# Hand-synchronised two-stage GNN pipeline: rolled-loop bounds, sync-engine DMA order, score accumulation in PSUM and identity constants reworked after a deadlock

A Trainium2 kernel in raw Bass, reviewed for correctness before it was run.

## The reference

~~~python
import numpy as np
import jax
import jax.numpy as jnp
def _softmax(x, axis=-1):
    return jax.nn.softmax(x, axis=axis)
def _gelu(x):
    return jax.nn.gelu(x, approximate=True)
def _silu(x):
    return jax.nn.silu(x)
def _sigmoid(x):
    return jax.nn.sigmoid(x)
def _layernorm(x, axis=-1, eps=1e-05):
    m = jnp.mean(x, axis=axis, keepdims=True)
    v = jnp.var(x, axis=axis, keepdims=True)
    return (x - m) / jnp.sqrt(v + eps)
def _scatter_add(tgt, idx, src, axis=0):
    return tgt.at[idx].add(src)
def _segment_sum(src, seg, n):
    return jax.ops.segment_sum(src, seg, n)
kernel_name = 'mk_adj_preln_d2_adj_r2_726514'
def setup_inputs(seed: int=0):
    np.random.seed(seed)
    _w = jnp.asarray
    def _rec_inputs():
        import jax
        import jax.numpy as jnp
        _gk = jax.random.key(seed)
        x = 7.22e-05 + 1 * jax.random.normal(jax.random.fold_in(_gk, 1), (128, 128, 256), jnp.float32)
        _w = (1.0 + jnp.arange(128, dtype=jnp.float32)) ** (-0.5)
        _w = _w / _w.mean()
        _pij = jnp.clip(0.03125 * _w[:, None] * _w[None, :], 0.0, 1.0)
        _a = jax.random.uniform(jax.random.fold_in(_gk, 2), (128, 128, 128)) < _pij
        adj = _a.astype(jnp.int32)
        return (x, adj)
    x, adj = _rec_inputs()
    def _L0_gnn_setup():
        import jax, jax.numpy as jnp
        import numpy as np
        ALPHA = 0.2
        NEG_INF = -1000000000.0
        key = jax.random.key(seed)
        k1, k2, k3, k4 = jax.random.split(key, 4)
        B, N, IN, OUT = (8, 1024, 256, 32)
        graph_input = jax.random.normal(k1, (B, N, IN), dtype=jnp.float32)
        adj = jax.random.randint(k2, (B, N, N), 0, 2, dtype=jnp.int32)
        W_fc = jax.random.normal(k3, (OUT, IN), dtype=jnp.float32) * (1.0 / np.sqrt(IN))
        W_attn = jax.random.normal(k4, (1, 2 * OUT), dtype=jnp.float32) * (1.0 / np.sqrt(2 * OUT))
        return {'graph_input': graph_input, 'adj': adj, 'W_fc': W_fc, 'W_attn': W_attn}
    _L0_gnn_all = _L0_gnn_setup()
    _L0_gnn_in = {k: v for k, v in _L0_gnn_all.items() if k in ('W_fc', 'W_attn')}
    del _L0_gnn_all
    def _L1_gnn_setup():
        import jax, jax.numpy as jnp
        import numpy as np
        L = 3
        D = 256
        B, N = (8, 512)
        EPS = 1e-05
        def layernorm(x, gamma, beta):
            mu = jnp.mean(x, axis=-1, keepdims=True)
            var = jnp.var(x, axis=-1, keepdims=True)
            return (x - mu) * jax.lax.rsqrt(var + EPS) * gamma + beta
        key = jax.random.key(seed)
        ks = jax.random.split(key, 12)
        s = 1.0 / np.sqrt(D)
        node_features = jax.random.normal(ks[0], (B, N, D), dtype=jnp.float32)
        adjacency_matrix = jax.random.randint(ks[1], (B, N, N), 0, 2, dtype=jnp.int32)
        return {'node_features': node_features, 'adjacency_matrix': adjacency_matrix, 'attn_w': jax.random.normal(ks[2], (L, 2 * D), dtype=jnp.float32) * (1.0 / np.sqrt(2 * D)), 'attn_b': jax.random.normal(ks[3], (L,), dtype=jnp.float32) * 0.01, 'W1': jax.random.normal(ks[4], (L, D, 4 * D), dtype=jnp.float32) * s, 'b1': jnp.zeros((L, 4 * D), dtype=jnp.float32), 'W2': jax.random.normal(ks[5], (L, 4 * D, D), dtype=jnp.float32) * (1.0 / np.sqrt(4 * D)), 'b2': jnp.zeros((L, D), dtype=jnp.float32), 'g1': jnp.ones((L, D), dtype=jnp.float32), 'beta1': jnp.zeros((L, D), dtype=jnp.float32), 'g2': jnp.ones((L, D), dtype=jnp.float32), 'beta2': jnp.zeros((L, D), dtype=jnp.float32)}
    _L1_gnn_all = _L1_gnn_setup()
    _L1_gnn_in = {k: v for k, v in _L1_gnn_all.items() if k in ('attn_w', 'attn_b', 'W1', 'b1', 'W2', 'b2', 'g1', 'beta1', 'g2', 'beta2')}
    del _L1_gnn_all
    return {'x': x, 'adj': adj, 'L0_gnn_W_fc': _L0_gnn_in['W_fc'], 'L0_gnn_W_attn': _L0_gnn_in['W_attn'], 'L1_gnn_attn_w': _L1_gnn_in['attn_w'], 'L1_gnn_attn_b': _L1_gnn_in['attn_b'], 'L1_gnn_W1': _L1_gnn_in['W1'], 'L1_gnn_b1': _L1_gnn_in['b1'], 'L1_gnn_W2': _L1_gnn_in['W2'], 'L1_gnn_b2': _L1_gnn_in['b2'], 'L1_gnn_g1': _L1_gnn_in['g1'], 'L1_gnn_beta1': _L1_gnn_in['beta1'], 'L1_gnn_g2': _L1_gnn_in['g2'], 'L1_gnn_beta2': _L1_gnn_in['beta2']}
def reference(x, adj, L0_gnn_W_fc, L0_gnn_W_attn, L1_gnn_attn_w, L1_gnn_attn_b, L1_gnn_W1, L1_gnn_b1, L1_gnn_W2, L1_gnn_b2, L1_gnn_g1, L1_gnn_beta1, L1_gnn_g2, L1_gnn_beta2):
    import jax
    import jax.numpy as jnp
    def _L0_gnn_ref(graph_input, adj, W_fc, W_attn):
        import jax, jax.numpy as jnp
        import numpy as np
        ALPHA = 0.2
        NEG_INF = -1000000000.0
        h = jnp.einsum('bni,oi->bno', graph_input, W_fc)
        out_dim = W_fc.shape[0]
        a1 = W_attn[0, :out_dim]
        a2 = W_attn[0, out_dim:]
        f1 = jnp.einsum('bno,o->bn', h, a1)
        f2 = jnp.einsum('bno,o->bn', h, a2)
        scores = jax.nn.leaky_relu(f1[:, :, None] + f2[:, None, :], negative_slope=ALPHA)
        scores = jnp.where(adj == 0, NEG_INF, scores)
        attn = jax.nn.softmax(scores, axis=2)
        h_prime = jnp.einsum('bnm,bmi->bni', attn, graph_input)
        return jax.nn.elu(h_prime)
    def _L1_gnn_ref(node_features, adjacency_matrix, attn_w, attn_b, W1, b1, W2, b2, g1, beta1, g2, beta2):
        import jax, jax.numpy as jnp
        import numpy as np
        L = 3
        D = 256
        B, N = (8, 512)
        EPS = 1e-05
        def layernorm(x, gamma, beta):
            mu = jnp.mean(x, axis=-1, keepdims=True)
            var = jnp.var(x, axis=-1, keepdims=True)
            return (x - mu) * jax.lax.rsqrt(var + EPS) * gamma + beta
        n = adjacency_matrix.shape[-1]
        mask = adjacency_matrix.astype(jnp.float32) + jnp.eye(n, dtype=jnp.float32) > 0
        x = node_features
        d = x.shape[-1]
        for l in range(attn_w.shape[0]):
            si = x @ attn_w[l, :d]
            sj = x @ attn_w[l, d:]
            scores = si[:, :, None] + sj[:, None, :] + attn_b[l]
            scores = jnp.where(scores >= 0, scores, 0.2 * scores)
            scores = jnp.where(mask, scores, -jnp.inf)
            attn = jax.nn.softmax(scores, axis=-1)
            agg = jnp.einsum('bij,bjd->bid', attn, x)
            h = layernorm(x + agg, g1[l], beta1[l])
            ff = jax.nn.gelu(h @ W1[l] + b1[l], approximate=False) @ W2[l] + b2[l]
            x = layernorm(h + ff, g2[l], beta2[l])
        return x
    h = jnp.maximum(_layernorm(x, axis=-1), 0.0)
    x = x + _L0_gnn_ref(h, adj, L0_gnn_W_fc, L0_gnn_W_attn)
    h = jnp.maximum(_layernorm(x, axis=-1), 0.0)
    x = x + _L1_gnn_ref(h, adj, L1_gnn_attn_w, L1_gnn_attn_b, L1_gnn_W1, L1_gnn_b1, L1_gnn_W2, L1_gnn_b2, L1_gnn_g1, L1_gnn_beta1, L1_gnn_g2, L1_gnn_beta2)
    return x
_drawn_inputs = setup_inputs
def setup_inputs(seed=0):
    import zlib
    import numpy as np
    out = dict(_drawn_inputs(seed))
    spreads = {'L1_gnn_b1': (0.0, 0.1),
     'L1_gnn_b2': (0.0, 0.1),
     'L1_gnn_g1': (1.0, 0.2),
     'L1_gnn_beta1': (0.0, 0.1),
     'L1_gnn_g2': (1.0, 0.2),
     'L1_gnn_beta2': (0.0, 0.1)}
    factors = {'L1_gnn_attn_b': 64.0}
    for name, (base, spread) in spreads.items():
        noise = np.random.default_rng([zlib.crc32(name.encode()), seed]).standard_normal(out[name].shape)
        drawn = base * np.exp(spread * noise) if base else spread * noise
        out[name] = jnp.asarray(drawn.astype(out[name].dtype))
    for name, factor in factors.items():
        out[name] = (out[name] * factor).astype(out[name].dtype)
    return out
~~~

## The kernel before

This version deadlocked:

~~~text
DeadlockException: Deadlock detected!
simulate(): machine quiescent with 25 timeline(s) still parked — deadlock:
  core 0 I-10423: parked on SemWait { wait: SyncWait { sync_type: semaphore, id: 108, ant_name: Some("adj_in"), wait_mode: sem_ge_imm, wait_value: Some(64), wait_reg: None }, receive_overhead_ns: 8 }
  core 0 I-5479: parked on SemWait { wait: SyncWait { sync_type: semaphore, id: 123, ant_name: Some("et_ps"), wait_mode: sem_ge_imm, wait_value: Some(2), wait_reg: None }, receive_overhead_ns: 4 }
  core 0 I-562: parked on DeviceAcquire { device: Engine { engine: PE, component: WAIT_STAGE }, role: OTHER, parts: DeviceParts { mask: 65535, mode: 0 } }
  core 0 I-562: parked on SemWait { wait: SyncWait { sync_type: semaphore, id: 121, ant_name: Some("e_ready"), wait_mode: sem_ge_imm, wait_value: Some(2), wait_reg: None }, receive_overhead_ns: 29 }
  core 0 I-563: parked on DeviceAcquire { device: Engine { engine: PE, component: WAIT_STAGE }, role: OTHER, parts: DeviceParts { mask: 65535, mode: 0 } }
  core 0 I-564: parked on DeviceAcquire { device: Engine { engine: PE, component: WAIT_STAGE }, role: OTHER, parts: DeviceParts { mask: 65535, mode: 0 } }
  core 0 I-565: parked on DeviceAcquire { device: Engine { engine: PE, component: WAIT_STAGE }, role: OTHER, parts: DeviceParts { mask: 65535, mode: 0 } }
  core 0 I-567: parked on DeviceAcquire { device: Engine { engine: PE, component: WAIT_STAGE }, role: OTHER, parts: DeviceParts { mask: 65535, mode: 0 } }
[cut]
~~~

~~~python
from contextlib import ExitStack
import concourse.bass as bass
from concourse import mybir
ALU = mybir.AluOpType
ACT = mybir.ActivationFunctionType
AX = mybir.AxisListType.X
F32 = mybir.dt.float32
F32R = mybir.dt.float32r
BF16 = mybir.dt.bfloat16
I32 = mybir.dt.int32
P = 128
T = 4
EPS = 1e-5
SLOPE = 0.2
BIG = 2.0 ** 100
class Step:
    def __init__(self, s, off=0):
        self.s, self.off = s, off
    def nth(self, unit, per=1, j=None):
        return unit * per + (per if j is None else j) + self.off * per
def build(nc, x, adj, w_fc, w_attn0, attn_w, attn_b, w1, b1, w2, b2, g1, beta1, g2, beta2, out):
    B, N, D = x.shape
    L = w1.shape[0]
    F = w1.shape[2]
    O = w_fc.shape[0]
    K1 = D // P
    C = F // P
    G = B // T
    U = L * G
    assert N == P and K1 == 2 and C == 8
    x_u = x.rearrange("(g t) n d -> g n t d", t=T)
    adj_u = adj.rearrange("(g t) n m -> g n t m", t=T)
    out_u = out.rearrange("(g t) n d -> g n t d", t=T)
    y_u = nc.dram_tensor("y_scratch", (max(L - 1, 1) * G, P, T, D), F32, kind="Internal").ap()
    r_u = nc.dram_tensor("r_scratch", (G, P, T, D), F32, kind="Internal").ap()
    ctx = ExitStack()
    with ctx:
        def sb(name, shape, dt=F32):
            return ctx.enter_context(nc.sbuf_tensor(name, shape, dt))
        def sem(name):
            return ctx.enter_context(nc.semaphore(name))
        w1_hi = sb("w1_hi", [P, L, K1, F], F32R)
        w1_lo = sb("w1_lo", [P, L, K1, F], F32R)
        w2_hi = sb("w2_hi", [P, L, C, D], F32R)
        w2_lo = sb("w2_lo", [P, L, C, D], F32R)
        b1_eff = sb("b1_eff", [P, L, C])
        g1_row = sb("g1_row", [P, L, D])
        bb_row = sb("bb_row", [P, L, D])
        g2_row = sb("g2_row", [P, L, D])
        beta2_row = sb("beta2_row", [P, L, D])
        aw_row = sb("aw_row", [P, L, 2 * D])
        ab_col = sb("ab_col", [P, L])
        g1_col = sb("g1_col", [P, L, K1])
        beta1_col = sb("beta1_col", [P, L, K1])
        b1_col = sb("b1_col", [P, L, C])
        a_col = sb("a_col", [O, 2])
        v_row = sb("v_row", [P, 2, D])
        ident = sb("ident", [P, P])
        ident_b = sb("ident_b", [P, P], BF16)
        eye_i = sb("eye_i", [P, P], I32)
        neg_half = sb("neg_half", [P, T])
        spare = sb("spare", [P, 1])
        xb = [sb(f"xb{i}", [P, T, D]) for i in range(2)]
        hb = [sb(f"hb{i}", [P, T, D]) for i in range(2)]
        zt_hi = sb("zt_hi", [P, K1, T * P], F32R)
        zt_lo = sb("zt_lo", [P, K1, T * P], F32R)
        g_hi = sb("g_hi", [P, C, T * P], F32R)
        g_lo = sb("g_lo", [P, C, T * P], F32R)
        e1 = sb("e1", [P, T, P])
        e2 = sb("e2", [P, T, P])
        et = sb("et", [P, T, P])
        wfc = et[0:O, :, :].rearrange("p t m -> p (t m)")[:, 0:D]
        ub = sb("ub", [P, T, D])
        vb = sb("vb", [P, T, D])
        xo = sb("xo", [P, T, D])
        adj_i = sb("adj_i", [P, T, P], I32)
        m1 = [sb(f"m1_{i}", [P, T, P], BF16) for i in range(2)]
        dots = [sb(f"dots_{i}", [P, 2, T]) for i in range(2)]
        junk = sb("junk", [P, 2, D])
        small = sb("small", [P, 5, T])
        cc = sb("cc", [P, 2, T])
        rsum = sb("rsum", [P, T])
        rinv = sb("rinv", [P, T])
        st1 = sb("st1", [P, T, 6])
        mv1 = sb("mv1", [P, T, 2])
        ve1 = sb("ve1", [P, T])
        rs1 = sb("rs1", [P, T])
        st2 = sb("st2", [P, T, 6])
        mv2 = sb("mv2", [P, T, 2])
        ve2 = sb("ve2", [P, T])
        rs2 = sb("rs2", [P, T])
        xin = [sb(f"xin{i}", [P, T, D]) for i in range(2)]
        h0 = [sb(f"h0_{i}", [P, T, D]) for i in range(2)]
        elu_e = vb
        elu_r = sb("elu_r", [P, T, D])
        et0 = sb("et0", [P, T, P])
        m0 = sb("m0", [P, T, P], BF16)
        dots0 = sb("dots0", [P, 2, T])
        small0 = sb("small0", [P, 5, T])
        cc0 = sb("cc0", [P, 2, T])
        rsum0 = sb("rsum0", [P, T])
        rinv0 = sb("rinv0", [P, T])
        st3 = sb("st3", [P, T, 6])
        mv3 = sb("mv3", [P, T, 2])
        ve3 = sb("ve3", [P, T])
        rs3 = sb("rs3", [P, T])
        nm3 = sb("nm3", [P, T])
        st4 = sb("st4", [P, T, 6])
        mv4 = sb("mv4", [P, T, 2])
        ve4 = sb("ve4", [P, T])
        rs4 = sb("rs4", [P, T])
        nm4 = sb("nm4", [P, T])
        bank = [ctx.enter_context(nc.psum_tensor(f"bank{i}", [P, 512], F32)) for i in range(5)]
        ps_y = bank[3:5]
        ps_s = ctx.enter_context(nc.psum_tensor("ps_s", [P, T * P], F32))
        ps_u = [ctx.enter_context(nc.psum_tensor(f"ps_u{i}", [P, 512], F32)) for i in range(2)]
        const_in = sem("const_in")
        w_in = sem("w_in")
        zeroed = sem("zeroed")
        ident_ready = sem("ident_ready")
        b1_ps = sem("b1_ps")
        v_ps = sem("v_ps")
        pro = sem("pro")
        w_ready = sem("w_ready")
        adj_in = sem("adj_in")
        x_in = sem("x_in")
        y_out = sem("y_out")
        r_in = sem("r_in")
        xin_in = sem("xin_in")
        r_out = sem("r_out")
        masks_sum = sem("masks_sum")
        masks_ready = sem("masks_ready")
        dots_ready = sem("dots_ready")
        scores_ready = sem("scores_ready")
        max_steps = sem("max_steps")
        cc_ready = sem("cc_ready")
        e12_ready = sem("e12_ready")
        e_ready = sem("e_ready")
        rinv_ready = sem("rinv_ready")
        et_ps = sem("et_ps")
        et_ready = sem("et_ready")
        agg_done = sem("agg_done")
        u_done = sem("u_done")
        st1_ready = sem("st1_ready")
        mv1_ready = sem("mv1_ready")
        ve1_ready = sem("ve1_ready")
        rs1_ready = sem("rs1_ready")
        z_ready = sem("z_ready")
        h_scaled = sem("h_scaled")
        h_ready = sem("h_ready")
        zt_ps = sem("zt_ps")
        zt_hi_ready = sem("zt_hi_ready")
        zt_lo_ready = sem("zt_lo_ready")
        ff1_done = sem("ff1_done")
        g_hi_ready = sem("g_hi_ready")
        gelu_done = sem("gelu_done")
        g_lo_ready = sem("g_lo_ready")
        ff2_done = sem("ff2_done")
        v_done = sem("v_done")
        st2_ready = sem("st2_ready")
        mv2_ready = sem("mv2_ready")
        ve2_ready = sem("ve2_ready")
        rs2_ready = sem("rs2_ready")
        z2_ready = sem("z2_ready")
        xo_scaled = sem("xo_scaled")
        xo_shifted = sem("xo_shifted")
        xo_ready = sem("xo_ready")
        masks0_ready = sem("masks0_ready")
        dots0_ready = sem("dots0_ready")
        scores0_ready = sem("scores0_ready")
        max0_steps = sem("max0_steps")
        cc0_ready = sem("cc0_ready")
        e12_0_ready = sem("e12_0_ready")
        e0_ready = sem("e0_ready")
        rinv0_ready = sem("rinv0_ready")
        et0_ps = sem("et0_ps")
        et0_ready = sem("et0_ready")
        agg0_done = sem("agg0_done")
        elu_parts = sem("elu_parts")
        elu_sum = sem("elu_sum")
        x1_ready = sem("x1_ready")
        st3_ready = sem("st3_ready")
        mv3_ready = sem("mv3_ready")
        ve3_ready = sem("ve3_ready")
        rs3_ready = sem("rs3_ready")
        nm3_ready = sem("nm3_ready")
        x_made = sem("x_made")
        st4_ready = sem("st4_ready")
        mv4_ready = sem("mv4_ready")
        ve4_ready = sem("ve4_ready")
        rs4_ready = sem("rs4_ready")
        nm4_ready = sem("nm4_ready")
        h0_ready = sem("h0_ready")
        def live(u):
            return 0 <= u < U
        def first(u):
            return 0 <= u < G
        def pick(units, st, u):
            if isinstance(st.off, int):
                return units[u + st.off]
            return units[bass.ds(st.off + u, 1)].rearrange("o n t d -> (o n) t d")
        def steps(eng, body):
            s = -5
            while s <= U:
                lo = next((a for a in [1] + [l * G + 1 for l in range(1, L)] if a == s), None)
                if lo is None:
                    body(Step(s))
                    s += 1
                    continue
                n = (G - 6) // 2
                with eng.Fori(0, n) as i:
                    i = nc.s_assert_within(i, 0, n - 1, skip_runtime_bounds_check_because="the loop ends before n")
                    for j in range(2):
                        body(Step(s + j, i * 2))
                s += 2 * n
        block = ctx.enter_context(nc.Block())
        @block.sync
        def _(sp):
            def spread(v):
                return v.partition_broadcast(P)
            sp.dma_start(a_col[:, :], w_attn0.rearrange("o (h k) -> k (o h)", h=2),
                         allow_slow_non_contiguous=True).then_inc(const_in, 16)
            sp.dma_start(wfc, w_fc).then_inc(const_in, 16)
            sp.dma_start(beta1_col[:, :, :], beta1.rearrange("l (k p) -> p l k", p=P),
                         allow_slow_non_contiguous=True).then_inc(const_in, 16)
            sp.dma_start(g1_col[:, :, :], g1.rearrange("l (k p) -> p l k", p=P),
                         allow_slow_non_contiguous=True).then_inc(const_in, 16)
            sp.dma_start(b1_col[:, :, :], b1.rearrange("l (c p) -> p l c", p=P),
                         allow_slow_non_contiguous=True).then_inc(const_in, 16)
            sp.dma_start(g1_row[:, :, :], spread(g1)).then_inc(const_in, 16)
            sp.dma_start(bb_row[:, :, :], spread(beta1)).then_inc(const_in, 16)
            sp.dma_start(ub[:, 0:L, :], spread(b2)).then_inc(const_in, 16)
            sp.dma_start(g2_row[:, :, :], spread(g2)).then_inc(const_in, 16)
            sp.dma_start(beta2_row[:, :, :], spread(beta2)).then_inc(const_in, 16)
            sp.dma_start(aw_row[:, :, :], spread(attn_w)).then_inc(const_in, 16)
            sp.dma_start(ab_col[:, :], spread(attn_b)).then_inc(const_in, 16)
            for l in range(L):
                if l:
                    sp.wait_ge(w_ready, K1 * l)
                for k in range(K1):
                    sp.dma_start(xb[k].rearrange("p t d -> p (t d)"), w1[l, k * P:(k + 1) * P, :]).then_inc(w_in, 16)
                    half = C // 2
                    sp.dma_start(hb[k][:, :, :], w2[l].rearrange("(c p) d -> p c d", p=P)[
                        :, k * half:(k + 1) * half, :]).then_inc(w_in, 16)
            def body(st):
                s = st.s
                if first(s + 5):
                    if first(s + 3):
                        sp.wait_ge(x1_ready, st.nth(s + 3))
                    elif first(s + 4):
                        sp.wait_ge(st4_ready, st.nth(s + 4))
                    sp.dma_start(xin[s % 2 ^ 1][:, :, :], pick(x_u, st, s + 5)).then_inc(xin_in, 16)
                if live(s + 4):
                    if live(s + 3) and s + 3 >= 0:
                        sp.wait_ge(masks_ready, st.nth(s + 3))
                    sp.dma_start(adj_i[:, :, :], pick(adj_u, st, (s + 4) % G)).then_inc(adj_in, 16)
                if first(s + 3):
                    sp.wait_ge(x1_ready, st.nth(s + 3))
                    sp.dma_start(pick(r_u, st, s + 3), elu_r[:, :, :]).then_inc(r_out, 16)
                if live(s - 1):
                    sp.wait_ge(xo_ready, st.nth(s - 1))
                    dst = pick(out_u, st, s - 1 - (L - 1) * G) if s - 1 >= (L - 1) * G else pick(y_u, st, s - 1)
                    sp.dma_start(dst, xo[:, :, :]).then_inc(y_out, 16)
                if live(s + 3) and s + 3 >= G:
                    sp.wait_ge(u_done, st.nth(s + 1))
                    sp.dma_start(xb[(s + 3) % 2][:, :, :], pick(y_u, st, s + 3 - G)).then_inc(x_in, 16)
                if live(s) and s >= (L - 1) * G:
                    if s > (L - 1) * G:
                        sp.wait_ge(xo_ready, st.nth(s - 1))
                    else:
                        sp.wait_ge(r_out, 16 * G)
                    sp.dma_start(xin[0][:, :, :], pick(r_u, st, s - (L - 1) * G)).then_inc(r_in, 16)
            steps(sp, body)
            sp.wait_ge(y_out, 16 * U)
            sp.wait_ge(r_out, 16 * G)
        @block.tensor
        def _(pe):
            pe.wait_ge(const_in, 16 * 12)
            for j in range(2):
                mm = pe.matmul(ps_s[:, j * D:(j + 1) * D], a_col[:, j:j + 1].to_broadcast((O, P)), wfc,
                               start=True, stop=True)
            mm.then_inc(v_ps, 1)
            for l in range(L):
                pe.wait_ge(w_in, 16 * 4 * (l + 1))
                if l:
                    pe.wait_ge(w_ready, K1 * l)
                for c in range(C):
                    for k in range(K1):
                        mm = pe.matmul(ps_u[0][:, c:c + 1],
                                       xb[k].rearrange("p t d -> p (t d)")[:, c * P:(c + 1) * P],
                                       beta1_col[:, l, k:k + 1], start=(k == 0), stop=(k == K1 - 1))
                mm.then_inc(b1_ps, 1)
            pe.wait_ge(w_ready, K1 * L)
            pe.wait_ge(ident_ready, 2)
            def score_rows(mask, dot, done):
                pe.matmul(ps_s[:, :], ident_b[:, :], mask.rearrange("p t m -> p (t m)"), start=True, stop=True)
                for t in range(T):
                    mm = pe.matmul(ps_s[:, t * P:(t + 1) * P], dot[:, 1, t:t + 1].to_broadcast((P, P)), ident[:, :],
                                   is_transpose=True, start=False, stop=True, skip_group_check=True)
                mm.then_inc(done, 1)
            def turn_weights(done):
                for t in range(T):
                    mm = pe.transpose(ps_s[:, t * P:(t + 1) * P], e1[:, t, :], ident[:, :])
                mm.then_inc(done, 1)
            def aggregate(weights, rows, done):
                for t in range(T):
                    pe.matmul(ps_u[t // 2][:, t % 2 * D:(t % 2 + 1) * D], weights[:, t, :], rows[:, t, :],
                              start=True, stop=True).then_inc(done, 1)
            def body(st):
                s = st.s
                l = s // G
                def hidden(c):
                    if not live(s):
                        return
                    if c == 0:
                        pe.wait_ge(zt_hi_ready, st.nth(s))
                        pe.wait_ge(zt_lo_ready, st.nth(s))
                    if c in (3, 4) and live(s - 1):
                        pe.wait_ge(v_done, st.nth(s - 1, 2, c - 2))
                    if c >= 5:
                        pe.wait_ge(g_lo_ready, st.nth(s, C, c - 4))
                    n = 0
                    for k in range(K1):
                        for w, z in ((w1_hi, zt_hi), (w1_hi, zt_lo), (w1_lo, zt_hi)):
                            mm = pe.matmul(bank[c % 5][:, :], w[:, l, k, c * P:(c + 1) * P], z[:, k, :],
                                           start=(n == 0), stop=(n == 3 * K1 - 1))
                            n += 1
                    mm.then_inc(ff1_done, 1)
                def second(r):
                    if not live(s):
                        return
                    for c in range(C):
                        if r == 0:
                            pe.wait_ge(g_lo_ready, st.nth(s, C, max(c + 1, 4)))
                        if r == 2 and c == 0:
                            pe.wait_ge(g_lo_ready, st.nth(s, C))
                        y = ps_y[r // 2][:, r % 2 * D:(r % 2 + 1) * D]
                        for n, (g, w) in enumerate(((g_hi, w2_hi), (g_hi, w2_lo), (g_lo, w2_hi))):
                            mm = pe.matmul(y, g[:, c, r * P:(r + 1) * P], w[:, l, c, :],
                                           start=(c == 0 and n == 0), stop=(c == C - 1 and n == 2))
                    mm.then_inc(ff2_done, 1)
                def transpose_z():
                    if not live(s + 1):
                        return
                    pe.wait_ge(z_ready, st.nth(s + 1))
                    if first(s + 3):
                        pe.wait_ge(elu_parts, st.nth(s + 3))
                    for k in range(K1):
                        for t in range(T):
                            mm = pe.transpose(ps_u[k][:, t * P:(t + 1) * P], ub[:, t, k * P:(k + 1) * P], ident[:, :])
                    mm.then_inc(zt_ps, 1)
                if first(s + 3):
                    pe.wait_ge(e0_ready, st.nth(s + 3))
                    turn_weights(et0_ps)
                hidden(0)
                hidden(1)
                if live(s + 2):
                    pe.wait_ge(dots_ready, st.nth(s + 2, 2 * T))
                    pe.wait_ge(masks_ready, st.nth(s + 2))
                    if first(s + 3):
                        pe.wait_ge(et0_ready, st.nth(s + 3))
                    elif live(s + 1):
                        pe.wait_ge(et_ready, st.nth(s + 1))
                    score_rows(m1[s % 2][:, :, :], dots[s % 2], scores_ready)
                hidden(2)
                if live(s + 1):
                    pe.wait_ge(et_ready, st.nth(s + 1))
                    if live(s):
                        pe.wait_ge(zt_lo_ready, st.nth(s))
                    aggregate(et, xb[(s + 1) % 2], agg_done)
                hidden(3)
                hidden(4)
                hidden(5)
                if first(s + 3):
                    pe.wait_ge(et0_ready, st.nth(s + 3))
                    if live(s + 1):
                        pe.wait_ge(u_done, st.nth(s + 1))
                    aggregate(et0, h0[(s + 3) % 2], agg0_done)
                hidden(6)
                hidden(7)
                second(0)
                if not first(s + 3):
                    transpose_z()
                second(1)
                if live(s + 2):
                    pe.wait_ge(e_ready, st.nth(s + 2))
                    turn_weights(et_ps)
                second(2)
                if first(s + 3):
                    transpose_z()
                second(3)
                if first(s + 4):
                    pe.wait_ge(dots0_ready, st.nth(s + 4, 2 * T))
                    pe.wait_ge(masks0_ready, st.nth(s + 4))
                    if live(s + 2):
                        pe.wait_ge(et_ready, st.nth(s + 2))
                    elif first(s + 3):
                        pe.wait_ge(et0_ready, st.nth(s + 3))
                    score_rows(m0[:, :, :], dots0, scores0_ready)
            steps(pe, body)
        @block.scalar
        def _(act):
            act.wait_ge(w_ready, K1 * L)
            def exps(cols):
                for t in range(T):
                    src = ps_s[:, t * P:(t + 1) * P]
                    act.activation(e1[:, t, :], src, ACT.Exp, bias=cols[:, 0, t:t + 1])
                    a = act.activation(e2[:, t, :], src, ACT.Exp, bias=cols[:, 1, t:t + 1], scale=SLOPE)
                return a
            def norm_relu(dst, src, rs, nm):
                for t in range(T):
                    a = act.activation(dst[:, t, :], src[:, t, :], ACT.Relu, bias=nm[:, t:t + 1], scale=rs[:, t:t + 1])
                return a
            def body(st):
                s = st.s
                if first(s + 3):
                    act.wait_ge(et0_ps, st.nth(s + 3))
                    if first(s + 2):
                        act.wait_ge(agg0_done, st.nth(s + 2, T))
                    act.activation(et0.rearrange("p t m -> p (t m)"), ps_s[:, :], ACT.Copy).then_inc(et0_ready, 1)
                if live(s):
                    for c in range(C):
                        act.wait_ge(ff1_done, st.nth(s, C, c + 1))
                        bias = b1_eff[:, s // G, c:c + 1]
                        act.activation(g_hi[:, c, :], bank[c % 5][:, :], ACT.Gelu, bias=bias).then_inc(g_hi_ready, 1)
                        act.wait_ge(g_hi_ready, st.nth(s, C, c + 1))
                        act.activation(bank[c % 5][:, :], bank[c % 5][:, :], ACT.Gelu, bias=bias).then_inc(gelu_done, 1)
                if live(s + 2):
                    act.wait_ge(cc_ready, st.nth(s + 2))
                    exps(cc).then_inc(e12_ready, 1)
                if first(s + 3):
                    act.wait_ge(rinv0_ready, st.nth(s + 3))
                    if first(s + 2):
                        act.wait_ge(x1_ready, st.nth(s + 2))
                        act.wait_ge(r_out, 16 * st.nth(s + 2))
                        act.wait_ge(x_made, st.nth(s + 2))
                    if live(s - 1):
                        act.wait_ge(xo_scaled, st.nth(s - 1))
                    for t in range(T):
                        if t % 2 == 0:
                            act.wait_ge(agg0_done, st.nth(s + 3, T, t + 2))
                        src = ps_u[t // 2][:, t % 2 * D:(t % 2 + 1) * D]
                        act.activation(elu_e[:, t, :], src, ACT.Exp, scale=rinv0[:, t:t + 1])
                        a = act.activation(elu_r[:, t, :], src, ACT.Relu, scale=rinv0[:, t:t + 1])
                    a.then_inc(elu_parts, 1)
                if live(s + 1) and not first(s + 3):
                    transposed_high(st)
                if live(s + 2):
                    act.wait_ge(et_ps, st.nth(s + 2))
                    if live(s + 1):
                        act.wait_ge(agg_done, st.nth(s + 1, T))
                    act.activation(et.rearrange("p t m -> p (t m)"), ps_s[:, :], ACT.Copy).then_inc(et_ready, 1)
                if live(s + 1) and first(s + 3):
                    transposed_high(st)
                if first(s + 3):
                    act.wait_ge(nm3_ready, st.nth(s + 3))
                    if live(s + 1):
                        act.wait_ge(u_done, st.nth(s + 1))
                        act.wait_ge(agg_done, st.nth(s + 1, T))
                    norm_relu(xb[(s + 3) % 2], elu_r, rs3, nm3).then_inc(x_made, 1)
                if first(s + 4):
                    act.wait_ge(cc0_ready, st.nth(s + 4))
                    if live(s + 2):
                        act.wait_ge(et_ps, st.nth(s + 2))
                    exps(cc0).then_inc(e12_0_ready, 1)
                if first(s + 5):
                    act.wait_ge(nm4_ready, st.nth(s + 5))
                    if first(s + 3):
                        act.wait_ge(agg0_done, st.nth(s + 3, T))
                    norm_relu(h0[(s + 5) % 2], xin[(s + 5) % 2], rs4, nm4).then_inc(h0_ready, 1)
            def transposed_high(st):
                act.wait_ge(zt_ps, st.nth(st.s + 1))
                for k in range(K1):
                    a = act.activation(zt_hi[:, k, :], ps_u[k][:, :], ACT.Copy)
                a.then_inc(zt_hi_ready, 1)
            steps(act, body)
        @block.vector
        def _(dve):
            done = [0]
            def link(ins):
                done[0] += 1
                ins.then_inc(pro, 1)
                dve.wait_ge(pro, done[0])
            link(dve.memset(neg_half[:, :], -0.5))
            dve.wait_ge(const_in, 16 * 12)
            link(dve.tensor_tensor(bb_row[:, :, :], bb_row[:, :, :], ub[:, 0:L, :], ALU.add))
            dve.wait_ge(v_ps, 1)
            link(dve.tensor_copy(v_row.rearrange("p a d -> p (a d)"), ps_s[:, :]))
            for l in range(L):
                dve.wait_ge(w_in, 16 * 4 * (l + 1))
                dve.wait_ge(b1_ps, l + 1)
                link(dve.tensor_tensor(b1_eff[:, l, :], ps_u[0][:, 0:C], b1_col[:, l, :], ALU.add))
                half = C // 2
                for k in range(K1):
                    raw = xb[k].rearrange("p t d -> p (t d)")
                    link(dve.tensor_scalar(raw, raw, g1_col[:, l, k:k + 1], None, ALU.mult))
                    dve.tensor_copy(w1_hi[:, l, k, :], raw)
                    link(dve.tensor_copy(w2_hi[:, l, k * half:(k + 1) * half, :], hb[k][:, :, :]))
                    link(dve.tensor_tensor(w1_lo[:, l, k, :], raw, w1_hi[:, l, k, :].bitcast(F32), ALU.subtract))
                    dve.tensor_tensor(w2_lo[:, l, k * half:(k + 1) * half, :], hb[k][:, :, :],
                                      w2_hi[:, l, k * half:(k + 1) * half, :].bitcast(F32),
                                      ALU.subtract).then_inc(w_ready, 1)
            def branch_biases(st, u, sm, dot, cols, per_head, steps_sem, ready):
                dve.tensor_reduce(sm[:, 0, :], ps_s.rearrange("p (t m) -> p t m", t=T), AX, ALU.max)
                if per_head is None:
                    dve.tensor_copy(sm[:, 1, :], dot[:, 0, :]).then_inc(steps_sem, 1)
                else:
                    dve.tensor_scalar(sm[:, 1, :], dot[:, 0, :], per_head, None, ALU.add).then_inc(steps_sem, 1)
                dve.wait_ge(steps_sem, st.nth(u, 3, 1))
                dve.tensor_tensor(sm[:, 2, :], sm[:, 0, :], sm[:, 1, :], ALU.add).then_inc(steps_sem, 1)
                dve.wait_ge(steps_sem, st.nth(u, 3, 2))
                dve.scalar_tensor_tensor(out=sm[:, 3, :], in0=sm[:, 2, :], scalar=SLOPE, in1=sm[:, 2, :],
                                         op0=ALU.mult, op1=ALU.max).then_inc(steps_sem, 1)
                dve.wait_ge(steps_sem, st.nth(u, 3, 3))
                dve.tensor_tensor(cols[:, 0, :], sm[:, 1, :], sm[:, 3, :], ALU.subtract)
                dve.scalar_tensor_tensor(out=cols[:, 1, :], in0=sm[:, 1, :], scalar=SLOPE, in1=sm[:, 3, :],
                                         op0=ALU.mult, op1=ALU.subtract).then_inc(ready, 1)
            def weights(st, u, rs, ri, e12, e_done, r_done):
                dve.wait_ge(e12, st.nth(u))
                for t in range(T):
                    ins = dve.scalar_tensor_tensor(out=e1[:, t, :], in0=e1[:, t, :], scalar=1.0, in1=e2[:, t, :],
                                                   op0=ALU.mult, op1=ALU.max, accum_out=rs[:, t:t + 1])
                ins.then_inc(e_done, 1)
                dve.wait_ge(e_done, st.nth(u))
                dve.reciprocal(ri[:, :], rs[:, :]).then_inc(r_done, 1)
            def row_dots(st, u, dot, rows, vec, ready):
                for t in range(T):
                    for j in range(2):
                        if t:
                            dve.wait_ge(ready, st.nth(u, 2 * T, 2 * t + j - 1))
                        dve.tensor_tensor_reduce(junk[:, j, :], rows[:, t, :], vec(j), 1.0, 0.0,
                                                 ALU.mult, ALU.add, dot[:, j, t:t + 1]).then_inc(ready, 1)
            def statistics(rows, st_t, ready):
                for t in range(T):
                    ins = dve.bn_stats(st_t[:, t, :], rows[:, t, :])
                ins.then_inc(ready, 1)
            def variance(st, u, st_t, mv, ve, mv_ready, ve_ready):
                for t in range(T):
                    ins = dve.bn_aggr(mv[:, t, :], st_t[:, t, :])
                ins.then_inc(mv_ready, 1)
                dve.wait_ge(mv_ready, st.nth(u))
                dve.tensor_scalar(ve[:, :], mv[:, :, 1], EPS, None, ALU.add).then_inc(ve_ready, 1)
            def normalise(rows, mv, rs, ready):
                for t in range(T):
                    ins = dve.tensor_scalar(rows[:, t, :], rows[:, t, :], mv[:, t, 0:1], rs[:, t:t + 1],
                                            ALU.subtract, ALU.mult)
                ins.then_inc(ready, 1)
            def body(st):
                s = st.s
                def g_low(c):
                    if not live(s):
                        return
                    dve.wait_ge(gelu_done, st.nth(s, C, c + 1))
                    dve.tensor_tensor(g_lo[:, c, :], bank[c % 5][:, :], g_hi[:, c, :].bitcast(F32),
                                      ALU.subtract).then_inc(g_lo_ready, 1)
                if live(s - 1):
                    dve.wait_ge(h_ready, st.nth(s - 1))
                    if live(s - 2):
                        dve.wait_ge(xo_scaled, st.nth(s - 2))
                    for r in range(2):
                        dve.wait_ge(ff2_done, st.nth(s - 1, T, 2 * r + 2))
                        dve.tensor_tensor(vb[:, 2 * r:2 * r + 2, :], ps_y[r].rearrange("p (t d) -> p t d", d=D),
                                          hb[(s - 1) % 2][:, 2 * r:2 * r + 2, :], ALU.add).then_inc(v_done, 1)
                    dve.wait_ge(v_done, st.nth(s - 1, 2))
                    statistics(vb, st2, st2_ready)
                    dve.wait_ge(st2_ready, st.nth(s - 1))
                g_low(0)
                if live(s - 1):
                    variance(st, s - 1, st2, mv2, ve2, mv2_ready, ve2_ready)
                g_low(1)
                if live(s + 2):
                    dve.wait_ge(scores_ready, st.nth(s + 2))
                    if live(s + 1):
                        dve.wait_ge(e12_ready, st.nth(s + 1))
                    branch_biases(st, s + 2, small, dots[s % 2], cc, ab_col[:, (s + 2) // G:(s + 2) // G + 1],
                                  max_steps, cc_ready)
                g_low(2)
                if live(s - 1):
                    dve.wait_ge(rs2_ready, st.nth(s - 1))
                    normalise(vb, mv2, rs2, z2_ready)
                g_low(3)
                for half in range(2):
                    if live(s + 1):
                        if half == 0 and live(s):
                            dve.wait_ge(h_ready, st.nth(s))
                            dve.wait_ge(zt_ps, st.nth(s))
                        dve.wait_ge(agg_done, st.nth(s + 1, T, 2 * half + 2))
                        for t in range(2 * half, 2 * half + 2):
                            ins = dve.scalar_tensor_tensor(
                                out=ub[:, t, :], in0=ps_u[t // 2][:, t % 2 * D:(t % 2 + 1) * D],
                                scalar=rinv[:, t:t + 1], in1=xb[(s + 1) % 2][:, t, :], op0=ALU.mult, op1=ALU.add)
                        if half:
                            ins.then_inc(u_done, 1)
                    g_low(4 + half)
                if live(s + 1):
                    dve.wait_ge(u_done, st.nth(s + 1))
                    statistics(ub, st1, st1_ready)
                    dve.wait_ge(st1_ready, st.nth(s + 1))
                g_low(6)
                if live(s + 1):
                    variance(st, s + 1, st1, mv1, ve1, mv1_ready, ve1_ready)
                g_low(7)
                if live(s + 1):
                    dve.wait_ge(rs1_ready, st.nth(s + 1))
                    normalise(ub, mv1, rs1, z_ready)
                if live(s + 2):
                    weights(st, s + 2, rsum, rinv, e12_ready, e_ready, rinv_ready)
                if first(s + 3):
                    dve.wait_ge(elu_parts, st.nth(s + 3))
                    dve.scalar_tensor_tensor(out=elu_e.rearrange("p t d -> p (t d)"),
                                             in0=elu_e.rearrange("p t d -> p (t d)"), scalar=1.0,
                                             in1=elu_r.rearrange("p t d -> p (t d)"),
                                             op0=ALU.min, op1=ALU.add).then_inc(elu_sum, 1)
                    dve.wait_ge(elu_sum, st.nth(s + 3))
                    dve.scalar_tensor_tensor(out=elu_r.rearrange("p t d -> p (t d)"),
                                             in0=elu_e.rearrange("p t d -> p (t d)"), scalar=-1.0,
                                             in1=xin[(s + 3) % 2].rearrange("p t d -> p (t d)"),
                                             op0=ALU.add, op1=ALU.add).then_inc(x1_ready, 1)
                    dve.wait_ge(x1_ready, st.nth(s + 3))
                    statistics(elu_r, st3, st3_ready)
                    dve.wait_ge(st3_ready, st.nth(s + 3))
                if live(s + 1):
                    dve.wait_ge(zt_hi_ready, st.nth(s + 1))
                    for k in range(K1):
                        ins = dve.tensor_tensor(zt_lo[:, k, :], ps_u[k][:, :], zt_hi[:, k, :].bitcast(F32),
                                                ALU.subtract)
                    ins.then_inc(zt_lo_ready, 1)
                if first(s + 3):
                    variance(st, s + 3, st3, mv3, ve3, mv3_ready, ve3_ready)
                if first(s + 5):
                    dve.wait_ge(xin_in, 16 * st.nth(s + 5))
                    statistics(xin[(s + 5) % 2], st4, st4_ready)
                    dve.wait_ge(st4_ready, st.nth(s + 5))
                if first(s + 3):
                    dve.wait_ge(rs3_ready, st.nth(s + 3))
                    dve.scalar_tensor_tensor(out=nm3[:, :], in0=mv3[:, :, 0], scalar=-1.0, in1=rs3[:, :],
                                             op0=ALU.mult, op1=ALU.mult).then_inc(nm3_ready, 1)
                if first(s + 5):
                    variance(st, s + 5, st4, mv4, ve4, mv4_ready, ve4_ready)
                if first(s + 4):
                    dve.wait_ge(scores0_ready, st.nth(s + 4))
                    branch_biases(st, s + 4, small0, dots0, cc0, None, max0_steps, cc0_ready)
                if first(s + 5):
                    dve.wait_ge(rs4_ready, st.nth(s + 5))
                    dve.scalar_tensor_tensor(out=nm4[:, :], in0=mv4[:, :, 0], scalar=-1.0, in1=rs4[:, :],
                                             op0=ALU.mult, op1=ALU.mult).then_inc(nm4_ready, 1)
                if live(s + 3):
                    if s + 3 < G:
                        dve.wait_ge(x_made, st.nth(s + 3))
                    else:
                        dve.wait_ge(x_in, 16 * st.nth(s + 3 - G))
                    l3 = (s + 3) // G
                    row_dots(st, s + 3, dots[(s + 3) % 2], xb[(s + 3) % 2],
                             lambda j: aw_row[:, l3, j * D:(j + 1) * D], dots_ready)
                if first(s + 4):
                    weights(st, s + 4, rsum0, rinv0, e12_0_ready, e0_ready, rinv0_ready)
                if first(s + 5):
                    dve.wait_ge(h0_ready, st.nth(s + 5))
                    row_dots(st, s + 5, dots0, h0[(s + 5) % 2], lambda j: v_row[:, j, :], dots0_ready)
            steps(dve, body)
        @block.gpsimd
        def _(pool):
            pool.memset(ident[:, :], 0.0).then_inc(zeroed, 1)
            pool.memset(ident_b[:, :], 0.0).then_inc(zeroed, 1)
            pool.memset(eye_i[:, :], 0).then_inc(zeroed, 1)
            pool.wait_ge(zeroed, 3)
            for m, one in ((ident, 1.0), (ident_b, 1.0), (eye_i, 1)):
                pool.affine_select(out=m[:, :], in_=m[:, :], compare_op=ALU.not_equal, fill=one, base=0,
                                   pattern=[[-1, P]], channel_multiplier=1).then_inc(ident_ready, 1)
            pool.wait_ge(ident_ready, 3)
            pool.wait_ge(w_ready, K1 * L)
            def all_graphs(row):
                return row.unsqueeze(1).to_broadcast((P, T, D))
            def take_waits():
                pool.tensor_tensor(spare[:, :], neg_half[:, 0:1], neg_half[:, 0:1], ALU.mult)
            def inverse_root(u, st, ve, rs, ve_ready, rs_ready):
                pool.wait_ge(ve_ready, st.nth(u))
                pool.tensor_tensor(rs[:, :], ve[:, :], neg_half[:, :], ALU.pow).then_inc(rs_ready, 1)
            def body(st):
                s = st.s
                if live(s - 1):
                    inverse_root(s - 1, st, ve2, rs2, ve2_ready, rs2_ready)
                if live(s + 4):
                    pool.wait_ge(adj_in, 16 * st.nth(s + 4))
                    if first(s + 4):
                        if first(s + 3):
                            pool.wait_ge(scores0_ready, st.nth(s + 3))
                        take_waits()
                        pool.tensor_scalar(m0[:, :, :], adj_i[:, :, :], 0.0, -BIG,
                                           ALU.is_equal, ALU.mult).then_inc(masks0_ready, 1)
                        pool.wait_ge(masks0_ready, st.nth(s + 4))
                    pool.tensor_tensor(adj_i[:, :, :], adj_i[:, :, :], eye_i[:, :].unsqueeze(1).to_broadcast((P, T, P)),
                                       ALU.add).then_inc(masks_sum, 1)
                    pool.wait_ge(masks_sum, st.nth(s + 4))
                    if live(s + 2):
                        pool.wait_ge(scores_ready, st.nth(s + 2))
                    take_waits()
                    pool.tensor_scalar(m1[s % 2][:, :, :], adj_i[:, :, :], 0.0, -BIG,
                                       ALU.is_le, ALU.mult).then_inc(masks_ready, 1)
                if live(s - 1):
                    l = (s - 1) // G
                    last = l == L - 1
                    pool.wait_ge(z2_ready, st.nth(s - 1))
                    if live(s - 2):
                        pool.wait_ge(y_out, 16 * st.nth(s - 2))
                    pool.tensor_tensor(xo[:, :, :], vb[:, :, :], all_graphs(g2_row[:, l, :]),
                                       ALU.mult).then_inc(xo_scaled, 1)
                    pool.wait_ge(xo_scaled, st.nth(s - 1))
                    pool.tensor_tensor(xo[:, :, :], xo[:, :, :], all_graphs(beta2_row[:, l, :]),
                                       ALU.add).then_inc(xo_shifted if last else xo_ready, 1)
                    if last:
                        nth = st.nth(s - 1 - (L - 1) * G)
                        pool.wait_ge(xo_shifted, nth)
                        pool.wait_ge(r_in, 16 * nth)
                        pool.tensor_tensor(xo[:, :, :], xo[:, :, :], xin[0][:, :, :], ALU.add).then_inc(xo_ready, 1)
                if live(s + 1):
                    l = (s + 1) // G
                    inverse_root(s + 1, st, ve1, rs1, ve1_ready, rs1_ready)
                    pool.wait_ge(z_ready, st.nth(s + 1))
                    if live(s - 1):
                        pool.wait_ge(v_done, st.nth(s - 1, 2))
                    h = hb[(s + 1) % 2]
                    pool.tensor_tensor(h[:, :, :], ub[:, :, :], all_graphs(g1_row[:, l, :]), ALU.mult).then_inc(h_scaled, 1)
                    pool.wait_ge(h_scaled, st.nth(s + 1))
                    pool.tensor_tensor(h[:, :, :], h[:, :, :], all_graphs(bb_row[:, l, :]), ALU.add).then_inc(h_ready, 1)
                if first(s + 3):
                    inverse_root(s + 3, st, ve3, rs3, ve3_ready, rs3_ready)
                if first(s + 5):
                    inverse_root(s + 5, st, ve4, rs4, ve4_ready, rs4_ready)
            steps(pool, body)
_INS = ["x", "adj", "L0_gnn_W_fc", "L0_gnn_W_attn", "L1_gnn_attn_w", "L1_gnn_attn_b", "L1_gnn_W1", "L1_gnn_b1",
        "L1_gnn_W2", "L1_gnn_b2", "L1_gnn_g1", "L1_gnn_beta1", "L1_gnn_g2", "L1_gnn_beta2"]
def kernel(**inputs):
    import numpy as np
    import concourse.bacc as bacc
    from concourse import mybir as mb
    from concourse.bass_utils import run_bass_kernel_spmd
    nc = bacc.Bacc("TRN2", target_bir_lowering=False, num_devices=1, dynamic_dma_scratch_size=1024)
    arrays, args = {}, []
    for name in _INS:
        a = np.ascontiguousarray(inputs[name])
        arrays[f"in_{name}"] = a
        args.append(nc.dram_tensor(f"in_{name}", a.shape, mb.dt.from_np(a.dtype), kind="ExternalInput").ap())
    out = nc.dram_tensor("out", inputs["x"].shape, mb.dt.float32, kind="ExternalOutput").ap()
    build(nc, *args, out)
    r = run_bass_kernel_spmd(nc, [arrays], core_ids=[0])
    return r.results[0]["out"]
~~~

## The change

The revision breaks the start-up deadlock by prefetching adjacency one step further ahead, at the top of the sync engine's step, before that queue waits on `x1_ready`. It starts the first rolled loop at step 2 and derives each trip count, so that every condition evaluated on the traced step holds for all trips. Score rows are now built by transposing the per-node dots into a freshly started bank and adding the mask by a final accumulating matmul. The integer identity is copied from the float identity rather than built separately.

~~~diff
--- before.py
+++ after.py
@@ -201,14 +201,13 @@
             return units[bass.ds(st.off + u, 1)].rearrange("o n t d -> (o n) t d")
         def steps(eng, body):
             s = -5
             while s <= U:
-                lo = next((a for a in [1] + [l * G + 1 for l in range(1, L)] if a == s), None)
-                if lo is None:
+                if s not in [2] + [l * G + 1 for l in range(1, L)]:
                     body(Step(s))
                     s += 1
                     continue
-                n = (G - 6) // 2
+                n = (G - 5 - s % G) // 2
                 with eng.Fori(0, n) as i:
                     i = nc.s_assert_within(i, 0, n - 1, skip_runtime_bounds_check_because="the loop ends before n")
                     for j in range(2):
                         body(Step(s + j, i * 2))
@@ -243,32 +242,30 @@
                     sp.dma_start(hb[k][:, :, :], w2[l].rearrange("(c p) d -> p c d", p=P)[
                         :, k * half:(k + 1) * half, :]).then_inc(w_in, 16)
             def body(st):
                 s = st.s
+                if live(s + 5):
+                    if live(s + 4):
+                        sp.wait_ge(masks_ready, st.nth(s + 4))
+                    sp.dma_start(adj_i[:, :, :], pick(adj_u, st, (s + 5) % G)).then_inc(adj_in, 16)
                 if first(s + 5):
                     if first(s + 3):
                         sp.wait_ge(x1_ready, st.nth(s + 3))
                     elif first(s + 4):
                         sp.wait_ge(st4_ready, st.nth(s + 4))
-                    sp.dma_start(xin[s % 2 ^ 1][:, :, :], pick(x_u, st, s + 5)).then_inc(xin_in, 16)
-                if live(s + 4):
-                    if live(s + 3) and s + 3 >= 0:
-                        sp.wait_ge(masks_ready, st.nth(s + 3))
-                    sp.dma_start(adj_i[:, :, :], pick(adj_u, st, (s + 4) % G)).then_inc(adj_in, 16)
+                    sp.dma_start(xin[(s + 5) % 2][:, :, :], pick(x_u, st, s + 5)).then_inc(xin_in, 16)
                 if first(s + 3):
                     sp.wait_ge(x1_ready, st.nth(s + 3))
                     sp.dma_start(pick(r_u, st, s + 3), elu_r[:, :, :]).then_inc(r_out, 16)
+                if live(s + 3) and s + 3 >= G:
+                    sp.wait_ge(u_done, st.nth(s + 1))
+                    sp.dma_start(xb[(s + 3) % 2][:, :, :], pick(y_u, st, s + 3 - G)).then_inc(x_in, 16)
                 if live(s - 1):
                     sp.wait_ge(xo_ready, st.nth(s - 1))
                     dst = pick(out_u, st, s - 1 - (L - 1) * G) if s - 1 >= (L - 1) * G else pick(y_u, st, s - 1)
                     sp.dma_start(dst, xo[:, :, :]).then_inc(y_out, 16)
-                if live(s + 3) and s + 3 >= G:
-                    sp.wait_ge(u_done, st.nth(s + 1))
-                    sp.dma_start(xb[(s + 3) % 2][:, :, :], pick(y_u, st, s + 3 - G)).then_inc(x_in, 16)
                 if live(s) and s >= (L - 1) * G:
-                    if s > (L - 1) * G:
-                        sp.wait_ge(xo_ready, st.nth(s - 1))
-                    else:
+                    if s == (L - 1) * G:
                         sp.wait_ge(r_out, 16 * G)
                     sp.dma_start(xin[0][:, :, :], pick(r_u, st, s - (L - 1) * G)).then_inc(r_in, 16)
             steps(sp, body)
             sp.wait_ge(y_out, 16 * U)
@@ -292,13 +289,13 @@
                 mm.then_inc(b1_ps, 1)
             pe.wait_ge(w_ready, K1 * L)
             pe.wait_ge(ident_ready, 2)
             def score_rows(mask, dot, done):
-                pe.matmul(ps_s[:, :], ident_b[:, :], mask.rearrange("p t m -> p (t m)"), start=True, stop=True)
-                for t in range(T):
-                    mm = pe.matmul(ps_s[:, t * P:(t + 1) * P], dot[:, 1, t:t + 1].to_broadcast((P, P)), ident[:, :],
-                                   is_transpose=True, start=False, stop=True, skip_group_check=True)
-                mm.then_inc(done, 1)
+                for t in range(T):
+                    pe.matmul(ps_s[:, t * P:(t + 1) * P], dot[:, 1, t:t + 1].to_broadcast((P, P)), ident[:, :],
+                              is_transpose=True, start=(t == 0), stop=True, skip_group_check=True)
+                pe.matmul(ps_s[:, :], ident_b[:, :], mask.rearrange("p t m -> p (t m)"),
+                          start=False, stop=True, skip_group_check=True).then_inc(done, 1)
             def turn_weights(done):
                 for t in range(T):
                     mm = pe.transpose(ps_s[:, t * P:(t + 1) * P], e1[:, t, :], ident[:, :])
                 mm.then_inc(done, 1)
@@ -661,13 +658,14 @@
         @block.gpsimd
         def _(pool):
             pool.memset(ident[:, :], 0.0).then_inc(zeroed, 1)
             pool.memset(ident_b[:, :], 0.0).then_inc(zeroed, 1)
-            pool.memset(eye_i[:, :], 0).then_inc(zeroed, 1)
-            pool.wait_ge(zeroed, 3)
-            for m, one in ((ident, 1.0), (ident_b, 1.0), (eye_i, 1)):
-                pool.affine_select(out=m[:, :], in_=m[:, :], compare_op=ALU.not_equal, fill=one, base=0,
+            pool.wait_ge(zeroed, 2)
+            for m in (ident, ident_b):
+                pool.affine_select(out=m[:, :], in_=m[:, :], compare_op=ALU.not_equal, fill=1.0, base=0,
                                    pattern=[[-1, P]], channel_multiplier=1).then_inc(ident_ready, 1)
+            pool.wait_ge(ident_ready, 2)
+            pool.tensor_copy(eye_i[:, :], ident[:, :]).then_inc(ident_ready, 1)
             pool.wait_ge(ident_ready, 3)
             pool.wait_ge(w_ready, K1 * L)
             def all_graphs(row):
                 return row.unsqueeze(1).to_broadcast((P, T, D))
~~~

## The check

The check is the build for the chip, then a run in the instruction-level simulator with its race detector on. The run must end, and the outputs must be finite and agree with the reference within bounds. The ways it can end:

A. it passes
B. a data race: two accesses to the same memory (SBUF, PSUM or DRAM) that nothing orders, a PSUM bank conflict among them
C. a semaphore race: a wait that different increments can meet, or an increment or clear that is not ordered with a wait and can change what the wait sees
D. deadlock or hang: instructions wait on each other for ever, whether the build finds the cycle, the simulator stops, or the run times out
E. NaN or inf turns up in an output or on the way
F. wrong values: finite, but they differ from the reference by more than the check allows
G. a read of memory that was never written or still holds another tile's data, or an access out of bounds
H. the build refuses the kernel: no space, an operand or instruction that the hardware rules do not allow, or a check of the builder such as low-precision accumulation
I. the chip stops the program with an error

## The review, before the run

**Old deadlock.** At s=-1 the sync engine waited for `x1_ready` of unit 2 before loading adjacency 3. Pool waited for `adj_in` 64 before producing `rs1`, and Vector needed `rs1` before `x1_ready`. Now adjacency 3 is loaded at s=-2, behind only `masks_ready` of unit 2. That mask needs adjacency 2 (loaded at s=-3), `scores0_ready` of unit 1 and `scores_ready` of unit 0, and none of these needs a later sync step. The cycle is gone.

**Other waits, steady state.**
- Vector's `xin_in(s+5)` needs sync to pass `masks_ready(s+4)` and `x1_ready(s+3)`. Both come earlier in step s.
- `y_out(s-2)`, awaited by Pool, is issued in sync step s-1.
- For s>=29, `x_in` needs `u_done(s+1)`, which Vector posts well before `row_dots`.
- Start-up (s=-5 to 0) and the handover (s=27 to 29) also resolve.

**Loop ranges.** G=32. The start at 2 gives n=12 and covers 2..25. The starts at 33 and 65 give n=13 and cover 33..58 and 65..90.
- At s=2 `live(s-2)` is true, so the rolled body carries the `xo_scaled` and `y_out` waits. A start at 1 would have omitted them from odd trips.
- `first(s+5)` reaches at most 30.
- `(s+5)%G` starts at 6 or 7 and reaches at most 31, without wrapping inside a loop.
- Layer indices stay constant and offsets are even, so buffer parity holds.

**Single-buffered `adj_i`.** The reload waits for `masks_ready(s+4)`, posted after Pool's last read. Only one DMA is ever outstanding on `adj_in`.

**`xin[0]` in the last layer.** The removed wait on `xo_ready(s-1)` is redundant, because the output store just above it waits for the same value. At s=64 `r_out` 16*G still guards `r_scratch`.

**`xb` reload and `y_scratch`.** `u_done(s+1)` follows both the aggregation and the residual read. The stored unit is 28 steps old, and its `y_out` reached sync through Pool's `xo_ready`.

**Shared PSUM.**
- `ps_s` passes in turn between scores, `exps`, `turn_weights` and the ACT copy, PE's overwrites of it guarded by `e0_ready`, `et0_ready`, `e_ready` or `et_ready`.
- `ps_u` reuse is ordered by `u_done`, `elu_parts` and `zt_lo_ready`.
- Banks 3 and 4 are guarded by `v_done` and `g_lo_ready`.

**Least trusted: `score_rows`.** The first transpose has `start=(t == 0)`. The Trainium skill's "PSUM — Partial Sum Buffer" page says a start clears written-bits over the whole 2 KiB bank of the touched quadrants. Transposes 1 to 3 therefore overwrite and set their own columns, and the mask matmul with `start=False` adds over all 512. This depends on fp32 transposes setting the bits. The same page reports that they do, unlike 2-byte ones. A simulator that differed would lose dots or add stale data, giving wrong finite values. The completion increment is now on the mask matmul, the last PE instruction of the group, so `dots` and `m1` reuse stays guarded.

**Identities.** `tensor_copy(eye_i, ident)` waits for both selects, and 0.0 and 1.0 convert exactly. PE's `ident_ready` 2 can be met only by the two float identities, since the third increment is issued after Pool's own wait for 2.

**Numerics.**
- A fully masked row in the first GNN gives -2^100 everywhere. The slope branch cancels exactly to exp(0)=1, matching the reference's uniform softmax.
- In the second GNN the self edge leaves no row empty.
- Apart from rounding, the softmax exponents never exceed zero. The hi/lo float32r products keep precision, and `b2`, `g1` and `beta1` are folded consistently.

**Build.** The changed calls reuse arguments already accepted. The new dtype pair, float32 to int32 on Pool, is an ordinary copy.

The remaining doubt is that the earlier run stopped at s=-1, so the rolled loops have never executed.

Chances: A 74%, B 7%, C 3%, D 3%, E 2%, F 7%, G 1%, H 2%, I 1%.

Forecast: A

## The result

The version passed the check.

## Why

**Start-up cycle.** The earlier run fixes this point. It shows a wait on `adj_in` for 64, which is 16 × 4, so adjacency unit 3. The old code waits for that value only in Pool at s=-1.

Code order in the old step s=-1:
- Sync has `sp.wait_ge(x1_ready, st.nth(s + 3))` first, value 3 for unit 2, and the `adj_i` load of unit 3 after it.
- Pool has the `adj_in` wait first and `inverse_root(s + 1, ...)`, which posts `rs1_ready`, after it.
- Vector has `dve.wait_ge(rs1_ready, ...)` first, then `weights` for unit 1 (`e_ready` 2), then `x1_ready` for unit 2.

Sync therefore waits for Vector, Vector for Pool, and Pool for sync. The printed waits on `e_ready` 2 and `et_ps` 2 follow from this. Sync's own `x1_ready` wait is not among the printed lines, so that link comes from the code.

The new first lines of the step load unit s+5 behind `sp.wait_ge(masks_ready, st.nth(s + 4))`. Unit 3 is now issued at s=-2. The mask of unit 2 that gates it needs nothing from a later sync step.

**`adj_i` and its semaphore.** `masks_ready` is posted by the last Pool instruction that reads `adj_i`, so the reload cannot overtake a read. That instruction itself follows `pool.wait_ge(adj_in, ...)`, so only one load is ever in flight and each value of `adj_in` has one meaning. With the old index `s + 3` kept under the new load, unit s+5 could overwrite unit s+4 while it was being read (not run).

**Rolled loops.** Python conditions are decided once, on the traced step. With G=32, `n = (G - 5 - s % G) // 2` gives 12, 13 and 13 trips, covering steps 2..25, 33..58 and 65..90.
- The largest `s + 5` values are 30, 63 and 95. One more trip would reach index 32 of `x_u` in the first loop, or of `adj_u` in the other two (not run).
- A start at 1 would trace `live(s - 2)` as false in the first body. Odd steps would then lose `pool.wait_ge(y_out, 16 * st.nth(s - 2))`, and Pool could rewrite `xo` under its store (not run; the old run stopped before any rolled loop).

**Score bank.** `start=(t == 0)` clears the written-bits of the bank once. Transposes 1 to 3 overwrite their own columns and set their bits, and the mask matmul with `start=False` adds over all 512 columns. With `start=True` on every transpose, the last one would clear the bits of the first three, and the mask would replace the dots of three graphs in four (not run). The Trainium skill's page "PSUM — Partial Sum Buffer" reports that an fp32 transpose set the bits in its tests and that a bf16- or fp8-output one did not.

**`xin[0]` without its own wait.** For s > 64, the steps that had the removed wait, the store just above already executes `sp.wait_ge(xo_ready, st.nth(s - 1))`. Pool posts that after it has read `xin[0]`.

**Layer reload.** It now precedes the store, but it keeps `sp.wait_ge(u_done, st.nth(s + 1))`. The `y_u` row it reads was stored 28 steps earlier.

**Identities.** `eye_i` is copied after `pool.wait_ge(ident_ready, 2)`, so PE's wait for 2 can be met only by the two float identities.

**Not settled.** Several edits were made together and no run isolates one. Whether the old score order gave right numbers is unknown, because that run never reached a comparison.

## On a chip

The run rests on the simulator's model of written-bits after fp32 transposes; the skill's PSUM page reports the same behaviour measured on trn2, but this kernel is not shown on a chip. The ScalarE page gives the `Exp` table an error budget of 400 ULP, so the margin against the reference on hardware is also open.

## The review in hindsight

The forecast was right. The deciding step was to rebuild the old cycle with numbers, `adj_in` 64 as unit 3 against `x1_ready` of unit 2, and then show that the new order issues that load at s=-2 behind only `masks_ready` of unit 2. Enumerating the three loop ranges closed the second risk. Naming `score_rows` as the least trusted place, and tying it to fp32 transposes setting the bits, was sound.

One statement is inexact: "A start at 1 would have omitted them from odd trips." The omission would fall in the first of the two bodies of every trip, that is, on odd steps. Of the two waits named there, `y_out` is the one that matters. The `xo_scaled` order also follows from Pool's own `xo_scaled` wait before it posts `rs1_ready`, which Vector awaits in the preceding step.

## What to carry to other kernels

When one queue issues loads for several consumers, list its waits in program order and check that no load sits behind a wait which needs that same load; issuing the prefetch a step earlier helps only if its own guard needs nothing that the same queue issues later. When a loop is rolled with conditions decided at trace time, check each condition and index over every trip, the first and the last to begin with, and look for a modulus or an equality that changes in between. When several PSUM writes share a bank and a later one accumulates onto all of them, set the start flag only on the first, check that it covers every quadrant the others write, and check that each earlier write sets the written-bits.
